# A change to a kernel

A Trainium2 kernel in raw Bass. Each change is traced through the code before it is run; then its result is given, and at the end why.

## The inputs

From the reference program:

~~~python
kernel_name = 'mk_adj_resnorm_d2_adj_r2_a623fd'
_drawn_inputs = setup_inputs
def setup_inputs(seed: int=0):
    np.random.seed(seed)
    _w = jnp.asarray
    def _rec_inputs():
        import jax
        import jax.numpy as jnp
        _gk = jax.random.key(seed)
        x = -0.000929 + 1 * jax.random.normal(jax.random.fold_in(_gk, 1), (8192, 64), jnp.float32)
        _a = jax.random.bernoulli(jax.random.fold_in(_gk, 2), 0.000488281, (8192, 8192))
        _a = jnp.logical_or(_a, jnp.swapaxes(_a, -1, -2))
        _a = jnp.logical_or(_a, jnp.eye(8192, dtype=bool))
        _af = _a.astype(jnp.float32)
        adj = _af
        return (x, adj)
    x, adj = _rec_inputs()
    def _L0_gnn_setup():
        import jax, jax.numpy as jnp
        import numpy as np
        N, D_IN, D_OUT = (8192, 64, 64)
        AVG_DEG = 32.0
        L2_EPS = 1e-12
        key = jax.random.key(seed)
        kx, ka, kw, kb = jax.random.split(key, 4)
        X = jax.random.normal(kx, (N, D_IN), dtype=jnp.float32)
        adj = (jax.random.uniform(ka, (N, N)) < AVG_DEG / N).astype(jnp.float32)
        bound = 1.0 / np.sqrt(2 * D_IN)
        W = jax.random.uniform(kw, (2 * D_IN, D_OUT), dtype=jnp.float32, minval=-bound, maxval=bound)
        b = jax.random.uniform(kb, (D_OUT,), dtype=jnp.float32, minval=-bound, maxval=bound)
        return {'X': X, 'adj': adj, 'W': W, 'b': b}
    _L0_gnn_all = _L0_gnn_setup()
    _L0_gnn_in = {k: v for k, v in _L0_gnn_all.items() if k in ('W', 'b')}
    del _L0_gnn_all
    def _L1_gnn_setup():
        import jax, jax.numpy as jnp
        import numpy as np
        N = 8192
        F = 64
        O = 64
        key = jax.random.key(seed)
        k1, k2, k3 = jax.random.split(key, 3)
        features = jax.random.normal(k1, (N, F), dtype=jnp.float32)
        adj = jax.random.uniform(k2, (N, N), dtype=jnp.float32)
        W = jax.random.normal(k3, (O, 2 * F), dtype=jnp.float32)
        return {'features': features, 'adj': adj, 'W': W}
    _L1_gnn_all = _L1_gnn_setup()
    _L1_gnn_in = {k: v for k, v in _L1_gnn_all.items() if k in ('W',)}
    del _L1_gnn_all
    return {'x': x, 'adj': adj, 'L0_gnn_W': _L0_gnn_in['W'], 'L0_gnn_b': _L0_gnn_in['b'], 'L1_gnn_W': _L1_gnn_in['W']}
def setup_inputs(seed=0):
    import zlib
    import numpy as np
    out = dict(_drawn_inputs(seed))
    spreads = {}
    factors = {'L0_gnn_b': 2.874}
    for name, (base, spread) in spreads.items():
        noise = np.random.default_rng([zlib.crc32(name.encode()), seed]).standard_normal(out[name].shape)
        drawn = base * np.exp(spread * noise) if base else spread * noise
        out[name] = jnp.asarray(drawn.astype(out[name].dtype))
    for name, factor in factors.items():
        out[name] = (out[name] * factor).astype(out[name].dtype)
    return out
~~~

## The kernel

This version passes the check below. Parts that the changes do not touch are left out, as marked.

~~~python
from contextlib import ExitStack
import concourse.bass as bass
from concourse import mybir
F32 = mybir.dt.float32
F16 = mybir.dt.float16
BF16 = mybir.dt.bfloat16
FP8 = mybir.dt.float8e4
U8 = mybir.dt.uint8
U16 = mybir.dt.uint16
U32 = mybir.dt.uint32
I32 = mybir.dt.int32
ALU = mybir.AluOpType
ACT = mybir.ActivationFunctionType
AX_X = mybir.AxisListType.X
N = 8192
F = 64
P = 128
NB = N // P
CH = 2048
NC = N // CH
CB = CH // P
R = 6
BR = 4
NE = NB // BR
# ... lines 25 to 28 left out
HP = 2 * F
XW = HP + 1
GW = HP + XW
PK = P // 8
PKW = PK // 4
IL = 4
# ... lines 35 to 41 stand in the diff
EPS = 1e-5
XS = 2.0 ** 11
GS = 2.0 ** 7
CS = 2 * XS
XSQ_MAX, XSQ_MIN = 1000.0, 2.0 ** -14
W_MAX = 7.9
# ... lines 48 to 55 left out
WIDTH = [W] * (NQ - 1) + [NB - TAIL]
# ... lines 57 to 66 left out
class Links:
    def __init__(self, eng, sem):
        self.eng, self.sem, self.n = eng, sem, 0
    def __call__(self, ins):
        self.n += 1
        ins.then_inc(self.sem, 1)
        self.eng.wait_ge(self.sem, self.n)
class LoopLinks:
    def __init__(self, eng, sem, settle, base):
        self.eng, self.sem, self.settle, self.base, self.n = eng, sem, settle, base, 0
    def __call__(self, ins):
        self.n += 1
        ins.then_inc(self.sem, 1)
# ... lines 80 to 86 left out
def gnn_kernel(nc, x, adj, w0, b0, w1, out):
    ctx = ExitStack()
    with ctx:
# ... lines 90 to 93 left out
        def sem(name):
            return ctx.enter_context(nc.semaphore(name))
        a_in = sb("a_in", [P, R, CH], F32)
        e8 = sb("e8", [P, NC, CH], U8)
# ... lines 98 to 101 left out
        xh = sb("xh", [P, NB, GW + 1], F16)
        xl = sb("xl", [P, 2, NB, F], F32)
        agg = sb("agg", [P, 2, BR, GW], F32)
        half_sum = sb("half_sum", [P, NB, NC], F32)
        junk = sb("junk", [P, 2, CH], U8)
        dcol = sb("dcol", [P, NB], F32)
        xsq = sb("xsq", [P, NB], F32)
        cat_in = sb("cat_in", [P, BR, 2 * F], F32)
        cat_t = sb("cat_t", [P, BR, P], F32)
        r_sb = sb("r_sb", [P, BR, F], F32)
        y_sb = sb("y_sb", [P, BR, F], F32)
        q_sb = sb("q_sb", [P, BR, F], F32)
        h_sb = sb("h_sb", [P, BR, F], F32)
        h_t = sb("h_t", [F, BR, P], F32)
        s_sb = sb("s_sb", [P, BR, F], F32)
        small = sb("small", [P, 8, BR], F32)
        fvar = sb("fvar", [P, 2, NB], F32)
        bad = sb("bad", [P, 4], F32)
        bad_i = sb("bad_i", [1, 1], I32)
# ... lines 121 to 128 left out
        w1_sb = sb("w1_sb", [P, F], F32)
        w2_sb = sb("w2_sb", [F, 2 * F], F32)
# ... lines 131 to 137 left out
        x_in, acc = xl[:, 0, :, :], xl[:, 1, :, :]
        g_hi, g_lo = (xh[:, :, i * F:(i + 1) * F] for i in range(2))
        x_hi, x_lo = (xh[:, :, HP + i * F:HP + (i + 1) * F] for i in range(2))
        e_pair = e8[:, :, :].rearrange("p c i -> p (c i)").bitcast(F16).rearrange(
            "p (c j i h) -> p c j i h", c=NC, i=P, h=IL // 2)
# ... lines 143 to 151 left out
        c_ps = ps("c_ps", [P, BR, P], F32)
        z_ps = ps("z_ps", [P, BR, P], F32)
        v_ps = [t[:, :, :].rearrange("p a b -> p (a b)").rearrange("p (k f) -> p k f", f=HP)
                for t in (u_ps, p_ps, s_ps)]
        u_rows = v_ps[0]
        z_flat = z_ps[:, :, :].rearrange("p k i -> p (k i)")
        s_in = [sem(f"s_in{i}") for i in range(R)]
        s_x = [sem(f"s_x{q}") for q in range(NC)]
# ... lines 160 to 162 left out
        s_w1t = sem("s_w1t")
        s_w1 = sem("s_w1")
# ... lines 165 to 167 left out
        s_xlo = sem("s_xlo")
        s_e = sem("s_e")
        s_half = sem("s_half")
        s_pps = sem("s_pps")
        s_pk = sem("s_pk")
        s_store = sem("s_store")
# ... lines 174 to 179 stand in the diff
        s_mean = sem("s_mean")
        s_own = sem("s_own")
# ... lines 182 to 187 stand in the diff
        s_hn = sem("s_hn")
        s_htps = sem("s_htps")
        s_ht = sem("s_ht")
        s_gps = sem("s_gps")
        s_ghi = sem("s_ghi")
        s_glo = sem("s_glo")
# ... lines 194 to 202 left out
        s_out = [sem(f"s_out{i}") for i in range(4)]
        s_bad = sem("s_bad")
        s_badps = sem("s_badps")
        s_flag = sem("s_flag")
# ... lines 207 to 217 left out
        def stored(s, row, rows):
            w = WIDTH[s] * PKW
            return store[:, BASE[s] + row * w:BASE[s] + (row + rows) * w]
        def lows(n):
            return low(row_seg(n))
        agg_flat = agg[:, :, :, :].rearrange("p a k f -> p (a k f)")
        hs_flat = half_sum[:, :, :].rearrange("p n c -> p (n c)")
        cat = agg_flat[:, 0:BR * 2 * F].rearrange("p (k f) -> p k f", f=2 * F)
        nsum = s_sb
# ... lines 227 to 235 left out
        g_in = [sem(f"g_in{c}") for c in range(NC)]
# ... lines 237 to 256 left out
        def if_bad(eng, general):
            eng.wait_ge(s_flag, 1)
            verdict = eng.value_load(bad_i[0:1, 0:1], min_val=0, max_val=P)
            with eng.If(verdict != 0):
                for i in range(4):
                    eng.wait_ge(s_out[i], 16 * NV // 4)
# ... lines 263 to 265 left out
        def _(sp):
            for n in range(NB):
                for c in range(NC):
                    t = n * NC + c
                    if t >= R:
                        sp.wait_ge(s_e, t - R + 1)
                        sp.wait_ge(s_half, t - R + 1)
                    sp.dma_start(a_in[:, t % R, :], adj_j[n // IL, n % IL, :, c * CH:(c + 1) * CH]).then_inc(s_in[t % R], 16)
            for g in range(NV):
                if g < NA:
                    sp.wait_ge(s_o, g + 1)
                else:
# ... lines 278 to 285 stand in the diff
                    sp.dma_start(g_feat[:, q * CB:(q + 1) * CB, 0:F], x_v[:, q * CB:(q + 1) * CB, :]).then_inc(g_x, 16)
                for layer in range(2):
                    with sp.Fori(0, NB) as n:
                        for c in range(NC):
                            sp.wait_ge(g_tps, n * GQ + (layer * NB * GQ + 1))
                            sp.dma_start(a_in[:, c, :], adj_v[bass.ds(n, 1), :, c * CH:(c + 1) * CH]
                                         .rearrange("a p c -> (a p) c")).then_inc(g_in[c], 16)
                with sp.Fori(0, NE) as e:
                    sp.wait_ge(g_o, e + 1)
                    sp.dma_start(out_v[bass.ds(e, 1), :, :, :].rearrange("a p k f -> (a p) k f"),
# ... lines 296 to 301 stand in the diff
                pe.wait_ge(s_e, n * NC + c + 1)
                if c % 2 == 0 and n:
                    pe.wait_ge(s_pk, (n - 1) * 2 + c // 2 + 1)
                for u in range(CB // 2):
                    at = ((c % 2) * CB // 2 + u) * PK
                    last = nc.tensor.matmul(p_ps[:, c // 2, at:at + PK], e_pair[:, c, u // 2, :, u % 2],
                                            pow_h[:, :], start=True, stop=True)
                last.then_inc(s_pps, 1)
            def sum_quarter(n, i):
                if i % 2 == 0:
                    pe.wait_ge(s_t, n * 2 + i // 2 + 1)
                if i == 0 and n >= 2:
                    pe.wait_ge(s_agg, n - 1)
                if n == 0:
                    pe.wait_ge(s_xlo, i + 1)
                for b in range(i * CB, (i + 1) * CB):
                    at = 0 if b < lows(n) else HP
                    last = nc.tensor.matmul(s_ps[:, n % 2, at:GW], t_sb[:, b // 2, b % 2::2], xh[:, b, at:GW],
                                            start=(b == 0), stop=False)
                if i == 3:
                    last = nc.tensor.matmul(s_ps[:, n % 2, HP:GW], id8[:, :], xh[:, n, HP:GW],
                                            start=False, stop=True)
                if i % 2:
                    last.then_inc(s_sum, 1)
# ... lines 326 to 336 left out
                                                    xh[:, low(q - 1) + b, part * F:(part + 1) * F],
                                                    start=(b + part == 0), stop=(b + part == W))
                    if r == r1 - r0 - 1:
                        last.then_inc(s_ups, 1)
            def transpose_cat(e):
                pe.wait_ge(s_mean, e + 1)
                pe.wait_ge(s_own, e + 1)
                if e:
                    pe.wait_ge(s_ht, e)
                for k in range(BR):
                    last = nc.tensor.transpose(c_ps[:, k, :], cat_in[:, k, :], ident[:, :])
                last.then_inc(s_catps, 1)
            def dense_products(src, w, bias):
                for k in range(BR):
                    last = nc.tensor.matmul(z_flat[:, k * F:(k + 1) * F], src[:, k, :], w[:, :],
                                            start=True, stop=not bias)
                    if bias:
                        last = nc.tensor.matmul(z_flat[:, k * F:(k + 1) * F], ones_f[0:1, :], b0_sb[0:1, :],
# ... lines 355 to 368 left out
            def transpose_h(e):
                pe.wait_ge(s_hn, e + 1)
                for k in range(BR):
                    last = nc.tensor.transpose(c_ps[0:F, k, :], h_sb[:, k, :], ident[:, :])
                last.then_inc(s_htps, 1)
            def dense_h(e):
# ... lines 375 to 377 left out
                for k in range(BR):
                    last = nc.tensor.matmul(z_ps[:, k, :], h_t[:, k, :], w2_sb[:, :], start=True, stop=True)
                last.then_inc(s_gps, 1)
            def tail_sums(j):
# ... lines 382 to 384 left out
                at = TAIL + (j // NV) * W
                for r in range(TG):
                    for b in range(W):
                        if j < NV:
                            last = nc.tensor.matmul(v_ps[j % 3][:, r, :], v_sb[:, j % VR, (r * W + b) // 2, b % 2::2],
                                                    xh[:, at + b, 0:HP], start=(b == 0), stop=(b == W - 1))
# ... lines 391 to 396 left out
            def general_pe():
                for t in (g_tps, g_use, g_catps):
                    pe.sem_inc(t, 1)
                for layer in range(2):
                    w, bias = ((w0_sb, True), (w1_sb, False))[layer]
                    def transpose_group(n, g):
                        if g % (GQ // NC) == 0:
                            pe.wait_ge(g_in[g * NC // GQ], n * 16 + (layer * NB + 1) * 16)
# ... lines 405 to 411 left out
                    pe.wait_ge(g_ready, layer * NE + 1)
# ... lines 413 to 425 left out
                    with pe.Fori(0, NE) as e:
                        b = e + layer * NE
                        pe.wait_ge(g_cat, b + 1)
                        for k in range(BR):
                            last = nc.tensor.transpose(c_ps[:, k, :], cat[:, k, :], ident[:, :])
                        last.then_inc(g_catps, 1)
                        pe.wait_ge(g_catt, b + 1)
# ... lines 433 to 445 stand in the diff
                for c in range(NC):
                    pack_chunk(n, c)
                    if e >= 0 and (k, c) == (1, 3):
# ... lines 449 to 456 stand in the diff
                        catch_up(n, c - 1)
                    if e >= 0 and (k, c) == (3, 1):
                        dense_h(e)
            e = NE - 1
            for c in range(NC):
                sum_quarter(NB - 1, c)
            pe.wait_ge(s_agg, NB)
# ... lines 464 to 476 left out
            pe.wait_ge(s_glo, NE)
            for j in range(NV, 2 * NV):
                tail_sums(j)
                if j == NV + 4:
                    pe.wait_ge(s_bad, 1)
                    nc.tensor.matmul(c_ps[0:1, 0, 0:1], bad[:, 0:1], ones_f[:, 0:1], start=True,
                                     stop=True).then_inc(s_badps, 1)
            if_bad(pe, general_pe)
        @block.scalar
        def _(act):
# ... lines 487 to 490 left out
            for q in range(NC):
# ... lines 492 to 495 left out
            def sum_codes(n, c):
                t = n * NC + c
# ... lines 498 to 500 left out
                nc.scalar.activation(junk[:, t % 2, :], halves[t % R], ACT.Copy, scale=1.0 / 128,
                                     accum_out=half_sum[:, n, c:c + 1]).then_inc(s_half, 1)
            def take_packed(n, h):
                act.wait_ge(s_pps, n * NC + 2 * h + 2)
                if n >= 2:
                    act.wait_ge(s_t, (n - 2) * 2 + h + 1)
                    act.wait_ge(s_store, n - 1)
                nc.scalar.activation(pk_u[:, n % 2, h * 256:(h + 1) * 256], p_ps[:, h, 0:256], ACT.Copy,
                                     bias=-CODE_SUM, scale=1024.0).then_inc(s_pk, 1)
            def take_sums(n):
                e, k = n // BR, n % BR
# ... lines 512 to 517 stand in the diff
                act.wait_ge(s_catps, e + 1)
                if e:
                    act.wait_ge(s_zps, e)
                nc.scalar.copy(cat_t[:, :, :].rearrange("p k i -> p (k i)"),
                               c_ps[:, :, :].rearrange("p k i -> p (k i)")).then_inc(s_catt, 1)
            def take_z(e):
                act.wait_ge(s_zps, e + 1)
# ... lines 525 to 531 stand in the diff
                    act.wait_ge(s_gps, e)
                nc.scalar.copy(h_t[:, :, :].rearrange("p k i -> p (k i)"),
                               c_ps[0:F, :, :].rearrange("p k i -> p (k i)")).then_inc(s_ht, 1)
            def take_g(e):
                act.wait_ge(s_gps, e + 1)
                nc.scalar.copy(g_hi[:, e * BR:(e + 1) * BR, :], z_ps[:, :, 0:F]).then_inc(s_ghi, 1)
            def split_x(q):
                act.wait_ge(s_x[q], 16)
                nc.scalar.activation(x_hi[:, q * CB:(q + 1) * CB, :], x_in[:, q * CB:(q + 1) * CB, :],
                                     ACT.Copy, scale=XS).then_inc(s_xhi, 1)
            def squares(g):
                act.wait_ge(s_vadd, NV + g + 1)
                if g >= 4:
                    act.wait_ge(s_fvar, g - 3)
                nc.scalar.activation(sqf[:, g % 4, :, :], acc[:, g * TG:(g + 1) * TG, :], ACT.Square
                                     ).then_inc(s_sq, 1)
            def finish(g):
                act.wait_ge(s_froot, g + 1)
                for k in range(TG):
                    n = g * TG + k
                    last = nc.scalar.activation(o_sb[:, g % 4, k, :], acc[:, n, :], ACT.Copy,
                                                scale=fvar[:, 1, n:n + 1])
                last.then_inc(s_o, 1)
            def general_act():
                act.sem_inc(g_tsb, 1)
                for layer in range(2):
                    with act.Fori(0, NB) as n:
                        for g in range(GQ):
# ... lines 560 to 563 left out
                                act.wait_ge(g_use, n * GQ + (layer * NB * GQ + 1))
                            nc.scalar.copy(g_t[:, g % 2, :, :], tf_ps[g % 2]).then_inc(g_tsb, 1)
                    with act.Fori(0, NE) as e:
                        b = e + layer * NE
                        act.wait_ge(g_catps, b + 2)
                        nc.scalar.copy(cat_t[:, :, :], c_ps[:, :, :]).then_inc(g_catt, 1)
# ... lines 570 to 588 stand in the diff
                if n >= 2:
                    take_sums(n - 2)
# ... lines 591 to 604 stand in the diff
            take_packed(NB - 1, 1)
            take_sums(NB - 2)
            take_sums(NB - 1)
            take_cat(e)
            take_z(e)
            take_h(e)
            take_g(e)
            for g in range(NV - 1):
                squares(g)
                if 1 <= g <= NA:
# ... lines 615 to 617 left out
        def _(dve):
            link = Links(dve, s_dve)
            bc = lambda t, k: t.unsqueeze(2).to_broadcast([P, k, F])
            dve.wait_ge(s_const, 1)
            link(nc.vector.tensor_copy(pow_f[:, :], ident[:, P - PK:P]))
            for g in range(6, -1, -1):
                link(nc.vector.scalar_tensor_tensor(out=pow_f[:, :], in0=pow_f[:, :], scalar=2.0,
                                                    in1=ident[:, g * PK:(g + 1) * PK], op0=ALU.mult, op1=ALU.add))
            nc.vector.tensor_scalar(id8[:, :], ident[:, :], 2.0, None, ALU.mult, saturate=False)
            nc.vector.tensor_copy(pow_h[:, :], pow_f[:, :]).then_inc(s_pow, 1)
            link(nc.vector.memset(xh[:, :, 2 * HP:GW], XS))
            def split_x(q):
                dve.wait_ge(s_xhi, q + 1)
                cols = slice(q * CB, (q + 1) * CB)
                nc.vector.scalar_tensor_tensor(out=x_lo[:, cols, :], in0=x_in[:, cols, :], scalar=XS,
                                               in1=x_hi[:, cols, :], op0=ALU.mult,
                                               op1=ALU.subtract).then_inc(s_xlo, 1)
            def guard_x(q):
                cols = slice(q * CB, (q + 1) * CB)
                link(nc.vector.tensor_tensor(scratch, x_in[:, cols, :], x_in[:, cols, :], ALU.mult))
                link(nc.vector.tensor_reduce(xsq[:, cols], scratch, AX_X, ALU.add))
            def centre_w(w, rows, one):
                if one:
                    link(nc.vector.tensor_tensor(w[0:F, :], w[0:F, :], ident[0:F, 0:F], ALU.add))
                link(nc.vector.tensor_reduce(small[0:rows, 0, 0:1], w, AX_X, ALU.add))
                link(nc.vector.tensor_scalar(small[0:rows, 0, 0:1], small[0:rows, 0, 0:1], 1.0 / F, None, ALU.mult))
                link(nc.vector.tensor_tensor(w, w, small[0:rows, 0, 0:1].to_broadcast([rows, F]), ALU.subtract))
            def weights():
                dve.wait_ge(s_w1, 1)
                centre_w(w1_sb[:, :], P, True)
                centre_w(w2_sb[:, 0:F], F, False)
                centre_w(w2_sb[:, F:2 * F], F, True)
                link(nc.vector.memset(bad[:, 1:2], 0.0))
                link(nc.vector.tensor_tensor(q_sb[0:F, 0, :], w2_sb[:, 0:F], w2_sb[:, 0:F], ALU.mult))
                link(nc.vector.tensor_reduce(bad[0:F, 1:2], q_sb[0:F, 0, :], AX_X, ALU.max))
                link(nc.vector.tensor_scalar(w2_sb[:, 0:F], w2_sb[:, 0:F], GS, None, ALU.mult))
                nc.vector.tensor_scalar(w2_sb[:, F:2 * F], w2_sb[:, F:2 * F], 2 * GS / CS, None,
                                        ALU.mult).then_inc(s_w2, 1)
            def bias():
# ... lines 657 to 659 left out
                for i in range(3):
                    link(nc.vector.tensor_copy(b0_part[:, :], b0_rest[:, :]))
                    link(nc.vector.tensor_copy(b0_one[:, :], b0_part[:, :]))
                    link(nc.vector.scalar_tensor_tensor(out=b0_sum[:, :], in0=b0_one[:, :], scalar=ident[0:3, i:i + 1],
                                                        in1=b0_sum[:, :], op0=ALU.mult, op1=ALU.add))
# ... lines 665 to 667 left out
            def compare(n, c):
                t = n * NC + c
                dve.wait_ge(s_in[t % R], 16 * (t // R + 1))
                if t >= NC:
                    dve.wait_ge(s_pps, t - NC + 1)
                nc.vector.tensor_scalar(e8[:, c, :], a_in[:, t % R, :], 1.0, float(CODE), ALU.is_equal,
                                        ALU.add).then_inc(s_e, 1)
            def unpack_planes(plane, src):
                for g in range(8):
                    op, by = (ALU.logical_shift_left, 6 - g) if g < 7 else (ALU.logical_shift_right, 1)
                    ins = nc.vector.tensor_scalar(plane(g), src, by, BIT4, op, ALU.bitwise_and)
                return ins
            def unpack(n, h):
# ... lines 681 to 683 left out
                half = slice(h * NB // 4, (h + 1) * NB // 4)
# ... lines 685 to 695 left out
            def add_piece(n):
                r0, r1 = piece(n)
                dve.wait_ge(s_ups, turn(n) + 1)
                dve.wait_ge(s_acc, (r1 - 1) // BR + 1)
                if turn(n):
                    dve.wait_ge(s_uadd, turn(n))
                rows = acc[:, r0:r1, :]
                nc.vector.tensor_tensor(rows, u_rows[:, 0:r1 - r0, 0:F], rows, ALU.add).then_inc(s_uadd, 1)
            def mean(e):
# ... lines 705 to 725 stand in the diff
                for k in range(BR):
                    ins = nc.vector.scalar_tensor_tensor(out=y_sb[:, k, :], in0=r_sb[:, k, :],
                                                         scalar=small[:, 2, k:k + 1], in1=x_in[:, e * BR + k, :],
                                                         op0=ALU.mult, op1=ALU.add, accum_out=small[:, 3, k:k + 1])
                link(ins)
                link(nc.vector.tensor_scalar(small[:, 4, :], small[:, 3, :], 1.0 / F, None, ALU.mult))
                for k in range(BR):
                    ins = nc.vector.scalar_tensor_tensor(out=q_sb[:, k, :], in0=y_sb[:, k, :],
                                                         scalar=small[:, 4, k:k + 1], in1=y_sb[:, k, :],
                                                         op0=ALU.subtract, op1=ALU.mult,
                                                         accum_out=small[:, 5, k:k + 1])
                link(ins)
                nc.vector.tensor_scalar(small[:, 5, :], small[:, 5, :], 1.0 / F, EPS, ALU.mult,
                                        ALU.add).then_inc(s_var, 1)
            def normalise(e):
# ... lines 741 to 743 left out
                for k in range(BR):
                    ins = nc.vector.tensor_scalar(h_sb[:, k, :], y_sb[:, k, :], small[:, 4, k:k + 1],
                                                  small[:, 6, k:k + 1], ALU.subtract, ALU.mult)
                ins.then_inc(s_hn, 1)
            def low_part(e):
                rows = slice(e * BR, (e + 1) * BR)
                dve.wait_ge(s_ghi, e + 1)
                nc.vector.tensor_tensor(g_lo[:, rows, :], z_ps[:, :, 0:F], g_hi[:, rows, :],
                                        ALU.subtract).then_inc(s_glo, 1)
            def begin_acc(e):
# ... lines 754 to 769 stand in the diff
                g, i = j % NV, j // NV
                if j >= VR:
                    dve.wait_ge(s_vps, j - VR + 1)
                dst = v_sb[:, j % VR, :, :].rearrange("p u i -> p (u i)").bitcast(U32).rearrange(
                    "p (k u w) -> p k u w", k=TG, w=P // 2)
                src = stored(NQ - 1, g * TG, TG).rearrange("p (k u w) -> p k u w", k=TG, w=2 * PKW)
                unpack_planes(lambda t: dst[:, :, :, 2 * t * PKW:2 * (t + 1) * PKW],
                              src[:, :, i * W // 2:(i + 1) * W // 2, :]).then_inc(s_v, 1)
            def add_tail(j):
                dve.wait_ge(s_vps, j + 1)
                if j >= NV:
                    dve.wait_ge(s_vadd, j)
                rows = acc[:, (j % NV) * TG:(j % NV + 1) * TG, :]
                ins = nc.vector.tensor_tensor(rows, v_ps[j % 3][:, :, 0:F], rows, ALU.add)
                if j < NV:
                    link(ins)
                    ins = nc.vector.tensor_tensor(rows, v_ps[j % 3][:, :, F:HP], rows, ALU.add)
                ins.then_inc(s_vadd, 1)
            def variance(g):
                rows = slice(g * TG, (g + 1) * TG)
                dve.wait_ge(s_sq, g + 1)
                link(nc.vector.tensor_reduce(fvar[:, 1, rows], sqf[:, g % 4, :, :], AX_X, ALU.add))
                nc.vector.scalar_tensor_tensor(out=fvar[:, 1, rows], in0=fvar[:, 1, rows], scalar=1.0 / F,
                                               in1=fvar[:, 0, rows], op0=ALU.mult, op1=ALU.add).then_inc(s_fvar, 1)
            def last_variance():
                rows = slice(NB - TG, NB)
                dve.wait_ge(s_vadd, 2 * NV)
                dve.wait_ge(s_fvar, NV - 4)
                for n in range(NB - TG, NB):
                    ins = nc.vector.scalar_tensor_tensor(out=sqf[:, (NV - 1) % 4, n % TG, :], in0=acc[:, n, :], scalar=1.0,
                                                         in1=acc[:, n, :], op0=ALU.mult, op1=ALU.mult,
                                                         accum_out=fvar[:, 1, n:n + 1])
                link(ins)
                nc.vector.scalar_tensor_tensor(out=fvar[:, 1, rows], in0=fvar[:, 1, rows], scalar=1.0 / F,
                                               in1=fvar[:, 0, rows], op0=ALU.mult, op1=ALU.add).then_inc(s_fvar, 1)
# ... lines 805 to 811 stand in the diff
                dve.wait_ge(s_half, NB * NC)
                tmp = u_sb[:, :, :].rearrange("p b i -> p (b i)").bitcast(F32)
                r_hs, sums, want = tmp[:, 0:NB * NC], tmp[:, NB * NC:NB * NC + NB], tmp[:, NB * NC + NB:NB * NC + 2 * NB]
                link(nc.vector.tensor_scalar(r_hs, hs_flat, ROUND, None, ALU.add))
                link(nc.vector.tensor_scalar(r_hs, r_hs, ROUND, None, ALU.subtract))
                link(nc.vector.tensor_tensor(r_hs, r_hs, hs_flat, ALU.not_equal))
                link(nc.vector.tensor_reduce(bad[:, 0:1], r_hs, AX_X, ALU.max))
                link(nc.vector.tensor_reduce(sums, half_sum[:, :, :], AX_X, ALU.add))
                link(nc.vector.tensor_scalar(want, dcol[:, :], 1.0 / CS, -1.0, ALU.mult, ALU.add))
                link(nc.vector.scalar_tensor_tensor(out=sums, in0=want, scalar=127.0, in1=sums, op0=ALU.mult,
                                                    op1=ALU.not_equal))
                link(nc.vector.tensor_reduce(bad[:, 2:3], sums, AX_X, ALU.max))
                link(nc.vector.tensor_scalar(sums, xsq[:, :], XSQ_MAX, None, ALU.is_gt))
                link(nc.vector.tensor_scalar(want, xsq[:, :], XSQ_MIN, None, ALU.is_lt))
                link(nc.vector.tensor_tensor(sums, sums, want, ALU.max))
                link(nc.vector.tensor_reduce(bad[:, 3:4], sums, AX_X, ALU.max))
                link(nc.vector.tensor_scalar(bad[:, 1:2], bad[:, 1:2], W_MAX * W_MAX, None, ALU.is_gt))
                link(nc.vector.tensor_reduce(sums[:, 0:1], bad[:, :], AX_X, ALU.max))
                nc.vector.tensor_copy(bad[:, 0:1], sums[:, 0:1]).then_inc(s_bad, 1)
# ... lines 831 to 836 stand in the diff
                    normalise(e)
# ... lines 838 to 866 stand in the diff
                    low_part(e)
                    begin_acc(e)
            e = NE - 1
            unpack(NB - 1, 0)
            add_piece(NB - 1)
            unpack(NB - 1, 1)
            dve.wait_ge(s_half, NB * NC)
            dve.wait_ge(s_e, NB * NC)
# ... lines 875 to 890 left out
            unpack_tail(7)
            add_tail(4)
            low_part(e)
            begin_acc(e)
            add_tail(5)
            unpack_tail(8)
# ... lines 897 to 902 stand in the diff
                                                op0=ALU.mult, op1=ALU.mult))
            unpack_tail(10)
            unpack_tail(11)
            verdict()
            for g in range(NV):
                if g >= 4:
# ... lines 909 to 914 stand in the diff
                if 1 <= g < 4:
                    variance(g - 1)
# ... lines 917 to 924 stand in the diff
                gb = link.n
                sm = g_small
                def mean1_steps(total, deg, rows, scale):
                    gl(nc.vector.tensor_scalar(degp1[:, bass.ds(rows, BR)], deg, scale, 1.0, ALU.mult, ALU.add))
                    gl(nc.vector.reciprocal(rdeg2[:, bass.ds(rows, BR)], degp1[:, bass.ds(rows, BR)]))
                    gl(nc.vector.tensor_scalar(sm[:, 1, :], degp1[:, bass.ds(rows, BR)], 1.0, None, ALU.max))
                    gl(nc.vector.reciprocal(sm[:, 2, :], sm[:, 1, :]))
                    gl(nc.vector.scalar_tensor_tensor(out=nsum[:, :, :], in0=total, scalar=scale,
                                                      in1=cat[:, :, 0:F], op0=ALU.mult, op1=ALU.add))
                    return nc.vector.tensor_tensor(cat[:, :, F:2 * F], nsum[:, :, :], bc(sm[:, 2, :], BR), ALU.mult)
                def centre(src):
                    gl(nc.vector.tensor_reduce(sm[:, 5, :], src, AX_X, ALU.add))
                    gl(nc.vector.tensor_scalar(sm[:, 5, :], sm[:, 5, :], 1.0 / F, None, ALU.mult))
                    gl(nc.vector.tensor_tensor(y_sb[:, :, :], src, bc(sm[:, 5, :], BR), ALU.subtract))
                def variances(y):
                    gl(nc.vector.tensor_tensor(q_sb[:, :, :], y, y, ALU.mult))
                    gl(nc.vector.tensor_reduce(sm[:, 6, :], q_sb[:, :, :], AX_X, ALU.add))
                    nc.vector.tensor_scalar(sm[:, 6, :], sm[:, 6, :], 1.0 / F, EPS, ALU.mult,
                                            ALU.add).then_inc(g_var, 1)
                dve.sem_inc(g_took, 1)
                dve.wait_ge(g_x, 16 * NC)
                nc.vector.memset(g_feat[:, :, F:F + 1], 1.0).then_inc(g_ready, 1)
                for layer in range(2):
# ... lines 948 to 954 left out
                    with dve.Fori(0, NE) as e:
                        b = e + layer * NE
# ... lines 957 to 967 left out
                        else:
                            nc.vector.tensor_tensor(cat[:, :, F:2 * F], total,
                                                    bc(rdeg2[:, bass.ds(e * BR, BR)], BR),
                                                    ALU.mult).then_inc(g_cat, 1)
                        dve.wait_ge(g_z, b + 1)
                        if layer == 0:
                            gl(nc.vector.tensor_tensor(q_sb[:, :, :], r_sb[:, :, :], r_sb[:, :, :], ALU.mult))
                            gl(nc.vector.tensor_reduce(sm[:, 3, :], q_sb[:, :, :], AX_X, ALU.add))
                            nc.vector.tensor_scalar(sm[:, 3, :], sm[:, 3, :], 1e-24, None, ALU.max).then_inc(g_var, 1)
                            dve.wait_ge(g_root, e * 2 + 1)
                            gl(nc.vector.tensor_tensor(y_sb[:, :, :], r_sb[:, :, :], bc(sm[:, 4, :], BR), ALU.mult))
                            gl(nc.vector.tensor_tensor(r_sb[:, :, :], y_sb[:, :, :], cat[:, :, 0:F], ALU.add))
                            centre(r_sb[:, :, :])
# ... lines 981 to 984 left out
                            nc.vector.tensor_tensor(feat, y_sb[:, :, :], bc(sm[:, 7, :], BR),
                                                    ALU.mult).then_inc(g_ready, 1)
                        else:
                            dve.wait_ge(g_out, e * 16 + 16)
                            centre(r_sb[:, :, :])
                            variances(y_sb[:, :, :])
                            dve.wait_ge(g_root, e + (2 * NE + 1))
                            nc.vector.tensor_tensor(o_sb[:, 0, 0:BR, :], y_sb[:, :, :], bc(sm[:, 7, :], BR),
                                                    ALU.mult).then_inc(g_o, 1)
                        assert gl.n == per + 1, gl.n
                    gb += NE * (per + 1)
            if_bad(dve, general_dve)
        @block.gpsimd
        def _(pool):
            link = Links(pool, s_pool)
            link(nc.gpsimd.memset(ident[:, :], 0.0))
            nc.gpsimd.memset(ones_f[:, :], 1.0)
            link(nc.gpsimd.memset(minus_half[:, :], -0.5))
            nc.gpsimd.affine_select(out=ident[:, :], in_=ident[:, :], compare_op=ALU.not_equal, fill=1.0,
                                    base=0, pattern=[[-1, P]], channel_multiplier=1).then_inc(s_const, 1)
            def root(i, e):
                pool.wait_ge(s_var, e * 2 + i + 1)
# ... lines 1007 to 1012 stand in the diff
                else:
                    for q in range(NC):
                        pool.wait_ge(s_x[q], 16)
                nc.gpsimd.tensor_copy(cat_in[:, :, 0:F], x_in[:, e * BR:(e + 1) * BR, :]).then_inc(s_own, 1)
            def keep(n):
                pool.wait_ge(s_pk, n * 2 + 2)
                for s in range(row_seg(n), NQ):
                    at = low(s) * PKW
                    ins = nc.gpsimd.tensor_copy(stored(s, n, 1), pk_w[:, n % 2, at:at + WIDTH[s] * PKW])
                ins.then_inc(s_store, 1)
            def final_root(g):
                pool.wait_ge(s_fvar, g + 1)
                rows = slice(g * TG, (g + 1) * TG)
                nc.gpsimd.tensor_tensor(fvar[:, 1, rows], fvar[:, 1, rows], minus_half[:, :],
                                        ALU.pow).then_inc(s_froot, 1)
            def general_pool():
# ... lines 1029 to 1031 left out
                    nc.gpsimd.tensor_tensor(g_small[:, dst, :], g_small[:, src, :], minus_half[:, 0:BR],
                                            ALU.pow).then_inc(g_root, 1)
                with pool.Fori(0, NE) as e:
                    g_root_step(0, e * 2 + 1)
                    g_root_step(1, e * 2 + 2)
                with pool.Fori(0, NE) as e:
# ... lines 1038 to 1053 stand in the diff
                final_root(g)
            if_bad(pool, general_pool)
def kernel(**inputs):
    import numpy as _np
    import concourse.bacc as _bacc
    from concourse import mybir as _mybir
# ... lines 1060 to 1070 left out
~~~

## The check

Each version is built for the chip and then run in the instruction-level simulator with its race detector on. The run must end, and the outputs must be finite and agree with the reference within bounds. A version can fail by a data race, a semaphore race, a deadlock, NaN or inf, wrong values, a read of memory that it has not written, or a refusal by the build. The simulator fills memory that was never written with NaN and refuses most reads of bytes that still belong to an earlier tile.

## Change 1, to the kernel above

~~~diff
--- before.py
+++ after.py
@@ -35,7 +35,7 @@
 CODE = 60
 CODE_SUM = 255.0 * (1024 + CODE)
 TG = 8
-NA = 4
+NA = 2
 NV = NB // TG
 VR = 6
 BIT4 = 0x40404040
@@ -174,6 +174,8 @@
         s_t = sem("s_t")
         s_sum = sem("s_sum")
         s_agg = sem("s_agg")
+        s_dcol = sem("s_dcol")
+        s_xsum = sem("s_xsum")
         s_u = sem("s_u")
         s_ups = sem("s_ups")
         s_uadd = sem("s_uadd")
@@ -182,6 +184,7 @@
         s_catps = sem("s_catps")
         s_catt = sem("s_catt")
         s_zps = sem("s_zps")
+        s_relu = sem("s_relu")
         s_r = sem("s_r")
         s_var = sem("s_var")
         s_root = sem("s_root")
@@ -278,8 +281,6 @@
                     sp.wait_ge(s_o_dve, g - NA + 1)
                 sp.dma_start(out_j[:, g * TG // IL:(g + 1) * TG // IL, :],
                              o_sb[:, g % 4, :, :].rearrange("p (j r) f -> p j (r f)", r=IL)).then_inc(s_out[g % 4], 16)
-            for i in range(4):
-                sp.wait_ge(s_out[i], 16 * NV // 4)
             def general_sp():
                 sp.sem_inc(g_out, 16)
                 for q in range(NC):
@@ -296,6 +297,8 @@
                                  o_sb[:, 0, 0:BR, :]).then_inc(g_out, 16)
                 sp.wait_ge(g_out, 16 * NE + 16)
             if_bad(sp, general_sp)
+            for i in range(4):
+                sp.wait_ge(s_out[i], 16 * NV // 4)
         @block.tensor
         def _(pe):
             def pack_chunk(n, c):
@@ -433,13 +436,15 @@
                         dense_products(cat_t, w, bias).then_inc(g_zps, 1)
             pe.wait_ge(s_const, 1)
             pe.wait_ge(s_pow, 1)
+            for c in range(NC):
+                pack_chunk(0, c)
             pe.wait_ge(s_w, 80)
             nc.tensor.transpose(c_ps[:, 0, 0:F], w1_raw[:, :], ident[0:F, 0:F])
             for i in range(2):
                 last = nc.tensor.transpose(c_ps[0:F, 1 + i, 0:F], w1_raw[:, i * F:(i + 1) * F], ident[0:F, 0:F])
             last.then_inc(s_w1t, 1)
             pe.wait_ge(s_w1, 1)
-            for n in range(NB):
+            for n in range(1, NB):
                 e, k = n // BR - 1, n % BR
                 if e >= 0 and k == 2:
                     dense(e)
@@ -449,8 +454,7 @@
                         transpose_cat(e)
                     if n == START[seg(n)] and n and c == 0:
                         pe.wait_ge(s_glo, low(seg(n)) // BR)
-                    if n:
-                        sum_quarter(n - 1, c)
+                    sum_quarter(n - 1, c)
                     if e >= 0 and (k, c) == (3, 0):
                         transpose_h(e)
                     if n >= START[1] and c in (1, 2):
@@ -512,6 +516,7 @@
                 act.wait_ge(s_sum, n * 2 + 2)
                 if k == 0 and e >= 2:
                     act.wait_ge(s_acc, e - 1)
+                    act.wait_ge(s_dcol, e - 1)
                 at = 0 if lows(n) else HP
                 nc.scalar.copy(agg[:, e % 2, k, at:GW], s_ps[:, n % 2, at:GW]).then_inc(s_agg, 1)
             def take_cat(e):
@@ -525,7 +530,9 @@
                 if e:
                     act.wait_ge(s_hn, e)
                 nc.scalar.activation(r_sb[:, :, :].rearrange("p k f -> p (k f)"), z_flat[:, 0:BR * F],
-                                     ACT.Relu).then_inc(s_r, 1)
+                                     ACT.Relu).then_inc(s_relu, 1)
+                act.wait_ge(s_relu, e + 1)
+                nc.scalar.activation(q_sb[:, :, :], r_sb[:, :, :], ACT.Square).then_inc(s_r, 1)
             def take_h(e):
                 act.wait_ge(s_htps, e + 1)
                 if e:
@@ -570,19 +577,20 @@
                         act.wait_ge(g_zps, b + 1)
                         nc.scalar.activation(r_sb[:, :, :].rearrange("p k i -> p (k i)"), z_flat[:, 0:BR * F],
                                              ACT.Copy if layer else ACT.Relu).then_inc(g_z, 1)
-            act.wait_ge(s_w1t, 1)
-            nc.scalar.copy(w1_sb[:, :], c_ps[:, 0, 0:F])
-            nc.scalar.copy(w2_sb[:, 0:F], c_ps[0:F, 2, 0:F])
-            nc.scalar.copy(w2_sb[:, F:2 * F], c_ps[0:F, 1, 0:F]).then_inc(s_w1, 1)
+            def take_weights():
+                act.wait_ge(s_w1t, 1)
+                nc.scalar.copy(w1_sb[:, :], c_ps[:, 0, 0:F])
+                nc.scalar.copy(w2_sb[:, 0:F], c_ps[0:F, 2, 0:F])
+                nc.scalar.copy(w2_sb[:, F:2 * F], c_ps[0:F, 1, 0:F]).then_inc(s_w1, 1)
             for n in range(NB):
                 e, k = n // BR - 1, n % BR
                 sum_codes(n, 0)
+                if n == 1:
+                    split_x(0)
                 if e >= 0 and k == 2:
                     take_z(e)
-                if n == 0:
-                    split_x(0)
                 sum_codes(n, 1)
-                if n == 0:
+                if n == 1:
                     split_x(1)
                 if n:
                     take_packed(n - 1, 1)
@@ -591,14 +599,15 @@
                 if e >= 0 and k == 3:
                     take_h(e)
                 sum_codes(n, 2)
-                if n == 0:
+                if n == 1:
                     split_x(2)
                 take_packed(n, 0)
                 if e >= 0 and k == 3:
                     take_g(e)
                 sum_codes(n, 3)
-                if n == 0:
+                if n == 1:
                     split_x(3)
+                    take_weights()
                 if e >= 0 and k == 1:
                     take_cat(e)
             e = NE - 1
@@ -705,21 +714,15 @@
                 rows = slice(e * BR, (e + 1) * BR)
                 dve.wait_ge(s_agg, (e + 1) * BR)
                 par = e % 2
-                link(nc.vector.tensor_copy(dcol[:, rows], agg[:, par, :, 2 * HP:GW].rearrange("p k o -> p (k o)")))
-                link(nc.vector.reciprocal(small[:, 0, :], dcol[:, rows]))
-                link(nc.vector.tensor_tensor(s_sb[:, :, :], agg[:, par, :, HP:HP + F], agg[:, par, :, HP + F:2 * HP],
-                                             ALU.add))
+                link(nc.vector.reciprocal(small[:, 0, :], agg[:, par, :, 2 * HP:GW].rearrange("p k o -> p (k o)")))
+                dve.wait_ge(s_xsum, e + 1)
                 if e:
                     dve.wait_ge(s_catps, e)
-                nc.vector.tensor_tensor(cat_in[:, :, F:2 * F], s_sb[:, :, :], bc(small[:, 0, :], BR),
+                nc.vector.tensor_tensor(cat_in[:, :, F:2 * F], agg[:, par, :, HP:HP + F], bc(small[:, 0, :], BR),
                                         ALU.mult).then_inc(s_mean, 1)
             def norm(e):
                 dve.wait_ge(s_r, e + 1)
-                for k in range(BR):
-                    ins = nc.vector.scalar_tensor_tensor(out=q_sb[:, k, :], in0=r_sb[:, k, :], scalar=1.0,
-                                                         in1=r_sb[:, k, :], op0=ALU.mult, op1=ALU.mult,
-                                                         accum_out=small[:, 1, k:k + 1])
-                link(ins)
+                link(nc.vector.tensor_reduce(small[:, 1, :], q_sb[:, :, :], AX_X, ALU.add))
                 nc.vector.tensor_scalar(small[:, 1, :], small[:, 1, :], 1e-24, None, ALU.max).then_inc(s_var, 1)
             def residual(e):
                 dve.wait_ge(s_root, e * 2 + 1)
@@ -754,16 +757,15 @@
                 par = e % 2
                 known = [k for k in range(BR) if lows(e * BR + k)]
                 if known:
-                    ks = slice(known[0], BR)
-                    link(nc.vector.tensor_tensor(s_sb[:, ks, :], agg[:, par, ks, 0:F], agg[:, par, ks, F:HP], ALU.add))
+                    dve.wait_ge(s_dcol, e + 1)
                 for k in range(BR):
                     n = e * BR + k
                     if k in known:
                         ins = nc.vector.scalar_tensor_tensor(out=acc[:, n, :], in0=z_ps[:, k, F:2 * F],
-                                                             scalar=dcol[:, n:n + 1], in1=s_sb[:, k, :],
+                                                             scalar=agg[:, par, k, 2 * HP:GW], in1=agg[:, par, k, 0:F],
                                                              op0=ALU.mult, op1=ALU.add)
                     else:
-                        ins = nc.vector.tensor_scalar(acc[:, n, :], z_ps[:, k, F:2 * F], dcol[:, n:n + 1], None,
+                        ins = nc.vector.tensor_scalar(acc[:, n, :], z_ps[:, k, F:2 * F], agg[:, par, k, 2 * HP:GW], None,
                                                       ALU.mult)
                 ins.then_inc(s_acc, 1)
             def unpack_tail(j):
@@ -805,7 +807,8 @@
             def scale_rows(g):
                 rows = slice(g * TG, (g + 1) * TG)
                 dve.wait_ge(s_froot, g + 1)
-                dve.wait_ge(s_out[g % 4], 16)
+                if g >= 4:
+                    dve.wait_ge(s_out[g % 4], 16)
                 nc.vector.tensor_tensor(o_sb[:, g % 4, :, :], acc[:, rows, :], bc(fvar[:, 1, rows], TG),
                                         ALU.mult).then_inc(s_o_dve, 1)
             def verdict():
@@ -831,6 +834,8 @@
             for n in range(NB):
                 e, k = n // BR - 1, n % BR
                 compare(n, 0)
+                if n == 1:
+                    split_x(0)
                 if n:
                     unpack(n - 1, 0)
                 if e >= 0 and k == 3:
@@ -838,29 +843,27 @@
                 if n > START[1]:
                     add_piece(n - 1)
                 compare(n, 1)
-                if n == 0:
-                    split_x(0)
+                if n == 1:
+                    split_x(1)
                 if n >= START[1]:
                     unpack_piece(n)
                 if e >= 0 and k == 2:
                     norm(e)
                 compare(n, 2)
-                if n == 0:
-                    split_x(1)
+                if n == 1:
                     split_x(2)
                 if n:
                     unpack(n - 1, 1)
                 if e >= 0 and k == 1:
                     mean(e)
                 compare(n, 3)
-                if n == 0:
+                if n == 1:
                     split_x(3)
-                if n == 1:
+                if n == 2:
                     weights()
-                if n == 2:
                     bias()
-                if 2 <= n < 6:
-                    guard_x(n - 2)
+                if 3 <= n < 7:
+                    guard_x(n - 3)
                 if e >= 0 and k == 2:
                     residual(e)
                 if e >= 0 and k == 3:
@@ -897,6 +900,7 @@
             add_tail(6)
             unpack_tail(9)
             dve.wait_ge(s_acc, NE)
+            dve.wait_ge(s_dcol, NE)
             add_tail(7)
             link(nc.vector.tensor_scalar(fvar[:, 0, :], dcol[:, :], 2 * GS / CS, None, ALU.mult))
             link(nc.vector.scalar_tensor_tensor(out=fvar[:, 0, :], in0=fvar[:, 0, :], scalar=EPS, in1=fvar[:, 0, :],
@@ -909,6 +913,9 @@
                     variance(g - 1)
                 if g >= NA + 2:
                     scale_rows(g - 2)
+                if g == NV - 1:
+                    dve.wait_ge(s_badps, 1)
+                    nc.vector.tensor_copy(bad_i[0:1, 0:1], c_ps[0:1, 0, 0:1]).then_inc(s_flag, 1)
                 add_tail(NV + g)
                 if g < 4:
                     unpack_tail(g + 12)
@@ -917,8 +924,6 @@
             last_variance()
             scale_rows(NV - 2)
             scale_rows(NV - 1)
-            dve.wait_ge(s_badps, 1)
-            nc.vector.tensor_copy(bad_i[0:1, 0:1], c_ps[0:1, 0, 0:1]).then_inc(s_flag, 1)
             def general_dve():
                 MEAN1, FINISH1, FINISH2 = 5, 9, 5
                 gl = LoopLinks(dve, s_dve, settle, link.n)
@@ -1007,6 +1012,17 @@
                 src, dst = ((1, 2), (5, 6))[i]
                 nc.gpsimd.tensor_tensor(small[:, dst, :], small[:, src, :], minus_half[:, 0:BR],
                                         ALU.pow).then_inc(s_root, 1)
+            def join_x(e):
+                pool.wait_ge(s_agg, (e + 1) * BR)
+                hi, lo = (agg[:, e % 2, :, HP + i * F:HP + (i + 1) * F] for i in range(2))
+                nc.gpsimd.tensor_tensor(hi, hi, lo, ALU.add).then_inc(s_xsum, 1)
+            def join_g(e):
+                known = [k for k in range(BR) if lows(e * BR + k)]
+                if known:
+                    hi, lo = (agg[:, e % 2, known[0]:BR, i * F:(i + 1) * F] for i in range(2))
+                    nc.gpsimd.tensor_tensor(hi, hi, lo, ALU.add)
+                nc.gpsimd.tensor_copy(dcol[:, e * BR:(e + 1) * BR],
+                                      agg[:, e % 2, :, 2 * HP:GW].rearrange("p k o -> p (k o)")).then_inc(s_dcol, 1)
             def own_rows(e):
                 if e:
                     pool.wait_ge(s_catps, e)
@@ -1038,16 +1054,22 @@
                     g_root_step(1, e + (2 * NE + 1))
             for n in range(NB):
                 e, k = n // BR - 1, n % BR
+                if e >= 0 and k == 1:
+                    join_x(e)
                 if e >= 0 and k == 2:
                     root(0, e)
                 if n:
                     keep(n - 1)
                 if e >= 0 and k == 0:
                     own_rows(e)
+                if e >= 0 and k == 1:
+                    join_g(e)
                 if e >= 0 and k == 2:
                     root(1, e)
             keep(NB - 1)
             own_rows(NE - 1)
+            join_x(NE - 1)
+            join_g(NE - 1)
             root(0, NE - 1)
             root(1, NE - 1)
             for g in range(NV):
~~~

### Trace

1. Hunks in order.
 - NA goes 4→2, which changes the split of final stores between `s_o` and `s_o_dve`.
 - New semaphores are s_dcol, s_xsum and s_relu.
 - SP moves its `s_out` waits after `if_bad`.
 - PE hoists `pack_chunk(0, c)` above the weight transposes, and its loop starts at n = 1.
 - ACT: `take_sums` gains an s_dcol wait; `take_z` adds a Square into q_sb; the weight copies become `take_weights()`, called at n == 1; the `split_x` calls move to n == 1.
 - DVE: `mean`, `norm` and `begin_acc` read agg and q_sb in new ways; `scale_rows` waits on s_out only for g ≥ 4; `split_x`, `weights`, `bias` and `guard_x` move later; a dcol wait is added; the flag copy moves to g == 7.
 - Pool: `join_x` and `join_g` add halves in agg in place and copy dcol.

2. NA = 2. SP waits on s_o for g = 0, 1 and on s_o_dve 1..6 for g = 2..7. On DVE, `if g >= NA + 2: scale_rows(g - 2)` gives groups 2..5 for g = 4..7, and the two calls after the loop give 6 and 7, so there are six increments. Slots 2 and 3 of o_sb get their first writer in groups 2 and 3, and group 4 waits for `s_out[0]` at 16. The counts agree.

3. SP's moved waits. `if_bad` still waits on all four s_out before the general branch, and the moved loop covers the ordinary path with 16·8/4 = 32 each. That is the same target as before.

4. PE start. `pack_chunk(0, c)` waits for s_e at 1..4 and skips the s_pk wait because n = 0. Each call ends with `last.then_inc(s_pps, 1)`, so s_pps reaches 4. PE then waits for s_w at 80, transposes into c_ps, raises s_w1t to 1, and meets `pe.wait_ge(s_w1, 1)`. Only after that does `for n in range(1, NB)` issue `pack_chunk(1, 0)`.

5. Who raises s_w1? The printed increment is the last line of `take_weights()`: `.then_inc(s_w1, 1)` on ACT. Its old place was before ACT's loop; now it stands under `if n == 1:` after `sum_codes(n, 3)` and `split_x(3)`. Does ACT reach that line without anything from PE's n = 1 trip?

6. ACT by hand, n = 0. `sum_codes(0, 0..3)` run on loaded chunks. `take_packed(0, 0)` waits for s_pps ≥ 0·4 + 0 + 2 = 2, which the hoisted packs supply.
 n = 1: e = 1//4 − 1 = −1, so the take_z, take_h, take_g and take_cat branches are off. `sum_codes(1, 0)`, `split_x(0)`, `sum_codes(1, 1)` and `split_x(1)` follow. `take_packed(0, 1)` waits for s_pps ≥ 0 + 2 + 2 = 4, which is just reached. Then come `sum_codes(1, 2)` and `split_x(2)`, and `take_packed(n, 0)` with n = 1.

7. That call begins `act.wait_ge(s_pps, n * NC + 2 * h + 2)` with n = 1, h = 0, NC = 4, so it needs s_pps ≥ 6. The fifth and sixth increments are those of `pack_chunk(1, 0)` and `pack_chunk(1, 1)`. Both lie on PE behind `pe.wait_ge(s_w1, 1)`. `take_weights()` lies on ACT behind this `take_packed`. ACT therefore holds at 4 of 6 while PE holds at 0 of 1. Each waits for an instruction behind the other's wait.

8. Could the order on a queue let either pass? The Trainium skill's overview states that each engine has its own instruction stream and program counter, and its TensorE page allows only LDWEIGHTS to be pulled ahead, while matmuls stay in program order. Here the explicit waits stand in each stream, so no later matmul or copy overtakes them. Could another increment feed s_pps? The printed increments come only from `pack_chunk`, and PE is stopped in any case. The earlier order avoided this: the weights were copied before either loop started.

9. The remaining engines join the stall. DVE's `compare(n, c)` for t ≥ 4 waits for s_pps ≥ t − 3. `compare(1, 3)`, t = 7, needs s_pps ≥ 4 and passes. `compare(2, 0)`, t = 8, needs 5 and blocks, unless an earlier wait for packed data (half 1 of n = 0 is taken) holds it first. `weights()` at n == 2 needs s_w1 as well. Pool's `keep(1)` needs s_pk = 4, which does not come.

10. Other new accesses, briefly.
 - `join_x` waits for s_agg and writes agg's HP.. columns before `mean` waits for s_xsum.
 - `join_g` touches the 0..2F columns and dcol, and `begin_acc` waits for s_dcol when a known row exists.
 - Pool's operands are in SBUF, so the ban on PSUM is kept.
 - The Square into q_sb follows a wait on s_relu. The previous reader of q_sb is DVE's residual, before s_var, and `act.wait_ge(s_hn, e)` in `take_z` covers it.
 - The flag copy at g = 7 reads c_ps. PE's flag matmul follows tail 12, and DVE has by then passed `add_tail(14)`, so PE has issued it.

 These close, but execution does not get that far.

11. The cycle of steps 4 to 7 depends on program order and fixed counts alone, not on timing, and it is met in the second row block, before any output. The forecast is that PE and ACT wait on each other for ever, s_w1 against s_pps, and the run is reported as a deadlock.

Verdict before the run: it deadlocks (chance of passing: 2 in 100).

### Result

The version deadlocked.

~~~text
DeadlockException: Deadlock detected!
simulate(): machine quiescent with 19 timeline(s) still parked — deadlock:
  core 0 I-13292: parked on SemWait { wait: SyncWait { sync_type: semaphore, id: 121, ant_name: Some("s_pps"), wait_mode: sem_ge_imm, wait_value: Some(6), wait_reg: None }, receive_overhead_ns: 8 }
  core 0 I-15238: parked on SemWait { wait: SyncWait { sync_type: semaphore, id: 117, ant_name: Some("s_xhi"), wait_mode: sem_ge_imm, wait_value: Some(4), wait_reg: None }, receive_overhead_ns: 7 }
  core 0 I-19223: parked on SemWait { wait: SyncWait { sync_type: semaphore, id: 122, ant_name: Some("s_pk"), wait_mode: sem_ge_imm, wait_value: Some(4), wait_reg: None }, receive_overhead_ns: 35 }
[cut]
~~~

## Trying a fix

Step 7 found it: the message's s_pps wait for 6 is ACT's `take_packed(1, 0)`. The s_xhi 4 and s_pk 4 waits, DVE's `split_x(3)` and Pool's `keep(1)`, follow from it. Calling `take_weights()` before that pack breaks the cycle and leaves PE's guard on `c_ps` alone.

~~~diff
--- before.py
+++ after.py
@@ -602,4 +602,5 @@
                 if n == 1:
                     split_x(2)
+                    take_weights()
                 take_packed(n, 0)
                 if e >= 0 and k == 3:
@@ -608,5 +609,4 @@
                 if n == 1:
                     split_x(3)
-                    take_weights()
                 if e >= 0 and k == 1:
                     take_cat(e)
~~~

Before the moved call ACT needs `s_pps` only up to 4, which the hoisted packs give. PE then raises `s_w1t`, ACT raises `s_w1`, and `pack_chunk(1, 0)` and `pack_chunk(1, 1)` bring `s_pps` to 6. All counts stay as they were. The remaining risk is a race that the early stop hid, likely around `q_sb` or the later `guard_x`, whose scratch is not printed. Chance of passing: 86 in 100.

The patched version passed the check.

The run confirms the cycle and the move; it was not run on a chip. The printed part of the message does not show PE's wait for `s_w1`; the code places it, and the patch bears it out. The patch cures the fault and keeps the change. The call could also stand at an earlier point of ACT's loop. The forecast's worry about `guard_x` guessed at left-out lines; the simulator reported no race there.

## Why change 1 failed

An engine's stream keeps its waits in program order, so a wait can be met only if no increment that it needs stands, directly or through other waits, behind that same wait. The order comes from the code; the Trainium skill's overview gives each engine its own instruction stream. Before the change, ACT's weight copies stood ahead of its loop. The skill's hang page names unsatisfiable semaphore waits as a cause, so a chip would hang too; not run.

The trace in hindsight. The forecast was right, and step 7 decided it.

Step 1 is wrong that `bias` moves later on DVE: it is called at n == 2, after `compare(n, 3)`, both before and after the change.

Step 9 is false on DVE: "`compare(2, 0)`, t = 8, needs 5 and blocks", with packed data as the only alternative. DVE stops earlier, at `split_x(3)` after `compare(1, 3)`, waiting for `s_xhi` ≥ 4 while ACT has raised it to 3. The Pool count in step 9, `s_pk` = 4, is right.

Step 10 is also wrong to call DVE's `residual` the previous reader of `q_sb`: `residual` writes it as `out=q_sb[:, k, :]`, and the reader is the `tensor_reduce` in `norm`. Both come before `s_hn`, so the cover it names still holds.

The stores, the Pool joins and the flag copy in steps 2, 3 and 10 stay in the patched version, which settles those doubts for the simulator only.

To carry over. When a producer is moved into a later loop trip, list every wait ahead of it on its engine and check that none needs, directly or through another engine, an increment that stands behind a wait for that producer. Increments that the other engine makes before that wait are safe to need, as long as they do not stand, directly or through another engine, behind a wait for that producer.
